# A change to a kernel

A Trainium2 kernel in Tile. Each change is traced through the code before it is run; then its result is given, and at the end why.

## The inputs

From the reference program:

~~~python
kernel_name = 'mk_adj_resnorm_d2_adj_256_fabafa'
def setup_inputs(seed: int = 0):
    np.random.seed(seed)
    _w = jnp.asarray
    def _rec_inputs():
        import jax
        import jax.numpy as jnp
        _gk = jax.random.key(seed)
        x = -0.0002928 + 1 * jax.random.normal(jax.random.fold_in(_gk, 1), (16, 1024, 256), jnp.float32)
        _a = jax.random.bernoulli(jax.random.fold_in(_gk, 2), 0.03125, (1024, 1024))
        _a = jnp.logical_or(_a, jnp.swapaxes(_a, -1, -2))
        _a = jnp.logical_or(_a, jnp.eye(1024, dtype=bool))
        _af = _a.astype(jnp.float32)
        _af = _af * jax.random.uniform(jax.random.fold_in(_gk, 3), (1024, 1024), jnp.float32, 0.05, 5.06092)
        adj = _af
        return x, adj
    x, adj = _rec_inputs()
    def _L0_gnn_setup():
        import jax, jax.numpy as jnp
        import numpy as np
        HEADS = 4
        key = jax.random.key(seed)
        k1, k2, k3 = jax.random.split(key, 3)
        B, N, C = (16, 1024, 256)
        x = jax.random.normal(k1, (B, N, C), dtype=jnp.float32)
        para = jnp.ones((1, C, 32, 32), dtype=jnp.float32)
        adj = jax.random.normal(k2, (N, N), dtype=jnp.float32)
        kv_w = jax.random.normal(k3, (C, 2 * C), dtype=jnp.float32) * 0.02
        return {'x': x, 'para': para, 'adj': adj, 'kv_w': kv_w}
    _L0_gnn_all = _L0_gnn_setup()
    _L0_gnn_in = {k: v for k, v in _L0_gnn_all.items() if k in ('para', 'kv_w', )}
    del _L0_gnn_all
    def _L1_gnn_setup():
        import jax, jax.numpy as jnp
        import numpy as np
        EPS = 1e-05
        def _batchnorm(x, gamma, beta):
            mu = jnp.mean(x, axis=0)
            var = jnp.var(x, axis=0)
            return (x - mu) * jax.lax.rsqrt(var + EPS) * gamma + beta
        key = jax.random.key(seed)
        ks = jax.random.split(key, 4)
        b, n, d, h, o = (32, 2048, 256, 512, 256)
        features = jax.random.normal(ks[0], (b, n, d), dtype=jnp.float32)
        A = jax.random.uniform(ks[1], (n, n), dtype=jnp.float32)
        lim1 = float(np.sqrt(6.0 / (d + h)))
        W1 = jax.random.uniform(ks[2], (h, d), minval=-lim1, maxval=lim1, dtype=jnp.float32)
        b1 = jnp.zeros((h,), jnp.float32)
        lim2 = float(np.sqrt(6.0 / (h + o)))
        W2 = jax.random.uniform(ks[3], (o, h), minval=-lim2, maxval=lim2, dtype=jnp.float32)
        b2 = jnp.zeros((o,), jnp.float32)
        g1 = jnp.ones((h,), jnp.float32)
        be1 = jnp.zeros((h,), jnp.float32)
        g2 = jnp.ones((o,), jnp.float32)
        be2 = jnp.zeros((o,), jnp.float32)
        return {'features': features, 'A': A, 'W1': W1, 'b1': b1, 'g1': g1, 'be1': be1, 'W2': W2, 'b2': b2, 'g2': g2, 'be2': be2}
    _L1_gnn_all = _L1_gnn_setup()
    _L1_gnn_in = {k: v for k, v in _L1_gnn_all.items() if k in ('W1', 'b1', 'g1', 'be1', 'W2', 'b2', 'g2', 'be2', )}
    del _L1_gnn_all
    return {
        "x": x,
        "adj": adj,
        "L0_gnn_para": _L0_gnn_in["para"],
        "L0_gnn_kv_w": _L0_gnn_in["kv_w"],
        "L1_gnn_W1": _L1_gnn_in["W1"],
        "L1_gnn_b1": _L1_gnn_in["b1"],
        "L1_gnn_g1": _L1_gnn_in["g1"],
        "L1_gnn_be1": _L1_gnn_in["be1"],
        "L1_gnn_W2": _L1_gnn_in["W2"],
        "L1_gnn_b2": _L1_gnn_in["b2"],
        "L1_gnn_g2": _L1_gnn_in["g2"],
        "L1_gnn_be2": _L1_gnn_in["be2"],
    }
~~~

## The kernel

This version passes the check below. Parts that the changes do not touch are left out, as marked.

~~~python
from contextlib import ExitStack
import numpy as np
import concourse.bass as bass
import concourse.tile as tile
from concourse import mybir
from concourse.masks import make_identity
from concourse._compat import with_exitstack
F32 = mybir.dt.float32
I32 = mybir.dt.int32
AF = mybir.ActivationFunctionType
ALU = mybir.AluOpType
AX = mybir.AxisListType
PSUM = bass.MemoryType.PSUM
DRAM = bass.MemoryType.DRAM
P = 128
HALF = 512
EPS = 1e-5
DEN_LIMIT = 1e25
@with_exitstack
def general_path(
    ctx: ExitStack,
    tc: tile.TileContext,
# ... lines 23 to 35 left out
):
    nc = tc.nc
    B, N, C = x.shape
    H = 4
    D = C // H
    NCH = N // P
    CC = C // P
    FH = W1.shape[0]
    HC = FH // P
    scale = float((1.0 + 1e-06) / (np.sqrt(D) + 1e-06))
    const = ctx.enter_context(tc.tile_pool(name="g_const", bufs=1))
    small = ctx.enter_context(tc.tile_pool(name="g_small", bufs=4))
    dram = ctx.enter_context(tc.tile_pool(name="g_scratch", bufs=1, space=DRAM))
    ps_s = ctx.enter_context(tc.tile_pool(name="g_ps_s", bufs=2, space=PSUM))
    ps_t = ctx.enter_context(tc.tile_pool(name="g_ps_t", bufs=2, space=PSUM))
    ps_o = ctx.enter_context(tc.tile_pool(name="g_ps_o", bufs=2, space=PSUM))
    def tile_s(name):
        return ps_s.tile([P, N], F32, tag="s", name=name)
    def tile_t(name):
        return ps_t.tile([P, HALF], F32, tag="t", name=name)
    def tile_o(name):
        return ps_o.tile([P, D], F32, tag="o", name=name)
    x1_d = [dram.tile([P, NCH, C], F32, tag=f"x1_{b}", name=f"x1_{b}") for b in range(B)]
    h_d = [dram.tile([P, HC, N], F32, tag=f"h_{b}", name=f"h_{b}") for b in range(B)]
    ident = const.tile([P, P], F32, name="ident")
    make_identity(nc, ident)
    mean_w = const.tile([P, P], F32, name="mean_w")
    nc.gpsimd.memset(mean_w, 1.0 / C)
    ones = const.tile([P, 1], F32, name="ones")
    nc.gpsimd.memset(ones, 1.0)
    mhalf = const.tile([P, NCH], F32, name="mhalf")
    nc.gpsimd.memset(mhalf, -0.5)
    def rsqrt(dst, src, eps):
        n = dst.shape[1]
        if eps:
            nc.gpsimd.tensor_scalar(dst, src, eps, None, ALU.add)
            src = dst
        nc.gpsimd.tensor_tensor(dst, src, mhalf[:, :n], ALU.pow)
    def layernorm(t, name):
        st = small.tile([P, NCH, 6], F32, tag="ln_st", name=f"st_{name}")
        mv = small.tile([P, NCH, 2], F32, tag="ln_mv", name=f"mv_{name}")
        rstd = small.tile([P, NCH], F32, tag="ln_rs", name=f"rs_{name}")
        for n in range(NCH):
            nc.vector.bn_stats(st[:, n, :], t[:, n, :])
            nc.vector.bn_aggr(mv[:, n, :], st[:, n, :])
        rsqrt(rstd, mv[:, :, 1], EPS)
        for n in range(NCH):
            nc.vector.tensor_scalar(
                t[:, n, :], t[:, n, :], mv[:, n, 0:1], rstd[:, n : n + 1], ALU.subtract, ALU.mult
            )
    cols = {}
    def load_columns():
        for name, src, k in (
            ("b1", b1, HC), ("g1", g1, HC), ("be1", be1, HC),
            ("b2", b2, CC), ("g2", g2, CC), ("be2", be2, CC),
        ):
            cols[name] = const.tile([P, k], F32, name=f"col_{name}")
            nc.gpsimd.dma_start(cols[name], src.rearrange("(k p) -> p k", p=P))
    w1T = const.tile([P, CC, FH], F32, name="w1T")
    w2T = const.tile([P, HC, C], F32, name="w2T")
    graph = ExitStack()
    adj_pool = graph.enter_context(tc.tile_pool(name="g_adj", bufs=1))
    adj_s = adj_pool.tile([P, NCH, N], F32, name="adj_s")
    with (
        tc.tile_pool(name="g_l0c", bufs=1) as l0c,
        tc.tile_pool(name="g_xp", bufs=3) as xp,
        tc.tile_pool(name="g_xTp", bufs=2) as xTp,
        tc.tile_pool(name="g_crp", bufs=1) as crp,
        tc.tile_pool(name="g_wgp", bufs=NCH) as wgp,
        tc.tile_pool(name="g_qkv", bufs=2) as qkv,
        tc.tile_pool(name="g_pp", bufs=3) as pp,
        tc.tile_pool(name="g_ptp", bufs=3) as ptp,
    ):
        para_s = l0c.tile([P, CC, N], F32, name="para_s")
        kvw_s = l0c.tile([P, CC, 2 * C], F32, name="kvw_s")
        st = {}
        def load_x(b):
            t = xp.tile([P, NCH, C], F32, tag="x", name=f"x_{b}")
            nc.sync.dma_start(t, x[b].rearrange("(n p) c -> p n c", p=P))
            st[b] = {"x": t}
# ... lines 116 to 120 left out
        def prologue(b):
            s = st[b]
            xt = s["x"]
            steps = []
            def step(f, *a):
                steps.append((f, a))
            def begin():
                s["xT"] = xTp.tile([P, CC, N], F32, tag="xT", name=f"xT_{b}")
                csum = small.tile([P, NCH], F32, tag="csum", name=f"csum_{b}")
                nc.vector.tensor_reduce(csum, xt, AX.X, ALU.add)
                s["ncol"] = small.tile([P, NCH], F32, tag="ncol", name=f"ncol_{b}")
                nc.vector.tensor_scalar(s["ncol"], csum, -1.0 / C, None, ALU.mult)
            def transpose_x(c, half):
                pt = tile_t(f"pxT_{b}_{c}_{half}")
                for j in range(4):
                    nc.tensor.transpose(
                        pt[:, j * P : (j + 1) * P], xt[:, 4 * half + j, c * P : (c + 1) * P], ident
                    )
                nc.vector.tensor_copy(s["xT"][:, c, half * HALF : (half + 1) * HALF], pt)
            def row_means():
                ps = tile_s(f"pcr_{b}")
                for half in range(2):
                    hs = slice(half * HALF, (half + 1) * HALF)
                    for c in range(CC):
                        nc.tensor.matmul(
                            ps[:, hs], mean_w, s["xT"][:, c, hs], start=(c == 0), stop=(c == CC - 1)
                        )
                s["crow"] = crp.tile([P, N], F32, tag="crow", name=f"crow_{b}")
                nc.scalar.copy(s["crow"], ps)
            def weights(n):
                w = wgp.tile([P, N], F32, tag="wg", name=f"wg_{b}_{n}")
                nc.scalar.activation(w, s["crow"], AF.Abs, bias=s["ncol"][:, n : n + 1])
                nc.scalar.activation(w, w, AF.Tanh, scale=0.5)
                nc.vector.scalar_tensor_tensor(
                    w, w, 1.0, adj_s[:, n, :], op0=ALU.subtract, op1=ALU.mult
                )
                s["wg", n] = w
            def graph_mm(c, part):
                if part == 0:
                    s["pg"] = tile_s(f"pg_{b}_{c}")
                    if c == 0:
                        s["qT"] = qkv.tile([P, CC, N], F32, tag="qT", name=f"qT_{b}")
                ps = s["pg"]
                for n in range(4 * part, 4 * part + 4):
                    for half in range(2):
                        hs = slice(half * HALF, (half + 1) * HALF)
                        nc.tensor.matmul(
                            ps[:, hs], xt[:, n, c * P : (c + 1) * P], s["wg", n][:, hs],
                            start=(n == 0), stop=(n == NCH - 1),
                        )
                if part == 1:
                    q = s["qT"][:, c, :]
                    nc.vector.scalar_tensor_tensor(
                        q, ps, -scale, para_s[:, c, :], op0=ALU.mult, op1=ALU.mult
                    )
                    nc.scalar.activation(q, q, AF.Relu)
            def keys(kc):
                if kc == 0:
                    s["kT"] = qkv.tile([P, CC, N], F32, tag="kT", name=f"kT_{b}")
                ps = tile_s(f"pk_{b}_{kc}")
                for c in range(CC):
                    for half in range(2):
                        hs = slice(half * HALF, (half + 1) * HALF)
                        nc.tensor.matmul(
                            ps[:, hs], kvw_s[:, c, kc * P : (kc + 1) * P], s["xT"][:, c, hs],
                            start=(c == 0), stop=(c == CC - 1),
                        )
                nc.scalar.copy(s["kT"][:, kc, :], ps)
            def values(pair):
                if pair == 0:
                    s["v"] = qkv.tile([P, NCH, C], F32, tag="v", name=f"v_{b}")
                pt = tile_t(f"pv_{b}_{pair}")
                for j in range(2):
                    n = 2 * pair + j
# ... lines 195 to 213 left out
            for c in range(CC):
                for part in range(2):
                    step(graph_mm, c, part)
            return steps
        units = [(b, h, n) for b in range(B) for h in range(H) for n in range(NCH)]
        A = {}
        def scores(i):
            b, h, n = units[i]
            r = slice((h % 2) * D, (h % 2) * D + D)
            qT, kT = st[b]["qT"], st[b]["kT"]
            ps = tile_s(f"ps_{i}")
            for half in range(2):
                hs = slice(half * HALF, (half + 1) * HALF)
                nc.tensor.matmul(
                    ps[:, hs], qT[r, h // 2, n * P : (n + 1) * P], kT[r, h // 2, hs],
                    start=True, stop=True,
                )
            nmax = small.tile([P, 1], F32, tag="nmax", name=f"nmax_{i}")
            nc.vector.tensor_reduce(nmax, ps, AX.X, ALU.max, negate=True)
            p = pp.tile([P, N], F32, tag="p", name=f"p_{i}")
            den = small.tile([P, 1], F32, tag="den", name=f"den_{i}")
            nc.scalar.activation(p, ps, AF.Exp, bias=nmax, scale=1.0, accum_out=den)
            rden = small.tile([P, 1], F32, tag="rden", name=f"rden_{i}")
            nc.vector.reciprocal(rden, den)
            A[i] = {"p": p, "rden": rden}
        def transpose_p(i):
            p = A[i]["p"]
            pT = ptp.tile([P, NCH, P], F32, tag="pT", name=f"pT_{i}")
            for half in range(2):
                pt = tile_t(f"ppT_{i}_{half}")
                for j in range(4):
                    m = 4 * half + j
# ... lines 246 to 249 left out
                if half == 0:
                    nc.vector.tensor_copy(dst, pt)
                else:
                    nc.scalar.copy(dst, pt)
            A[i]["pT"] = pT
        def outputs(i):
            b, h, n = units[i]
            s, a = st[b], A.pop(i)
            po = tile_o(f"po_{i}")
            hs = slice(h * D, (h + 1) * D)
            for m in range(NCH):
                nc.tensor.matmul(
                    po, a["pT"][:, m, :], s["v"][:, m, hs], start=(m == 0), stop=(m == NCH - 1)
                )
            xs = s["x"][:, n, hs]
            nc.vector.scalar_tensor_tensor(xs, po, a["rden"], xs, op0=ALU.mult, op1=ALU.add)
            if h == H - 1 and n == NCH - 1:
                layernorm(s["x"], f"l0_{b}")
                nc.gpsimd.dma_start(x1_d[b], s["x"])
                del st[b]
# ... lines 270 to 293 left out
    def transpose_weights(src, dst, rows, colsn, pool):
        t = pool.tile([P, rows // P, colsn], F32, name=f"wl_{rows}")
        nc.sync.dma_start(t, src.rearrange("(r p) c -> p r c", p=P))
        for c in range(colsn // P):
            pt = tile_t(f"pw_{rows}_{c}")
            for r in range(rows // P):
                nc.tensor.transpose(pt[:, r * P : (r + 1) * P], t[:, r, c * P : (c + 1) * P], ident)
            nc.vector.tensor_copy(dst[:, c, :], pt[:, :rows])
    bn1_st = const.tile([P, HC, 2 * B, 6], F32, name="bn1_st")
    bn2_st = const.tile([P, CC, 2 * B, 6], F32, name="bn2_st")
    with (
        tc.tile_pool(name="g_wl", bufs=1) as wl,
        tc.tile_pool(name="g_ah", bufs=1) as ah,
        tc.tile_pool(name="g_x1p", bufs=3) as x1p,
        tc.tile_pool(name="g_aggp", bufs=2) as aggp,
        tc.tile_pool(name="g_hp", bufs=2) as hp,
    ):
        transpose_weights(W1, w1T, FH, C, wl)
        transpose_weights(W2, w2T, C, FH, wl)
        rows = ah.tile([P, NCH], F32, name="rows")
        diag = ah.tile([P, NCH], F32, name="diag")
        deg = ah.tile([P, NCH], F32, name="deg")
        dinv = ah.tile([P, NCH], F32, name="dinv")
        scr = ah.tile([P, P], F32, name="scr")
        ahT = ah.tile([P, NCH, N], F32, name="ahT")
        for n in range(NCH):
# ... lines 320 to 324 left out
            nc.vector.tensor_reduce(rows[:, n : n + 1], adj_s[:, n, :], AX.X, ALU.add)
        pcol = tile_o("pcol")
        for m in range(NCH):
            for n in range(NCH):
                nc.tensor.matmul(
                    pcol[:, m : m + 1], adj_s[:, n, m * P : (m + 1) * P], ones,
                    start=(n == 0), stop=(n == NCH - 1),
                )
# ... lines 333 to 337 left out
        for m in range(NCH):
            for half in range(2):
                pt = tile_t(f"pah_{m}_{half}")
                for j in range(4):
                    nc.tensor.transpose(
# ... lines 343 to 348 left out
        def aggregate(b):
            xt = x1p.tile([P, NCH, C], F32, tag="x1", name=f"x1l_{b}")
            nc.sync.dma_start(xt, x1_d[b])
            t = aggp.tile([P, CC, N], F32, tag="agg", name=f"agg_{b}")
            for c in range(CC):
                ps = tile_s(f"pagg_{b}_{c}")
                for m in range(NCH):
                    for half in range(2):
                        hs = slice(half * HALF, (half + 1) * HALF)
                        nc.tensor.matmul(
                            ps[:, hs], xt[:, m, c * P : (c + 1) * P], ahT[:, m, hs],
# ... lines 360 to 363 left out
        def linear1(b):
            t = agg.pop(b)
            ht = hp.tile([P, HC, N], F32, tag="h", name=f"hw_{b}")
            for k in range(HC):
                ps = tile_s(f"ph_{b}_{k}")
                for c in range(CC):
                    for half in range(2):
                        hs = slice(half * HALF, (half + 1) * HALF)
                        nc.tensor.matmul(
                            ps[:, hs], w1T[:, c, k * P : (k + 1) * P], t[:, c, hs],
# ... lines 374 to 387 left out
    def batchnorm_coeffs(stats, gamma, k, name):
        mv = const.tile([P, k, 2], F32, name=f"{name}_mv")
        sg = const.tile([P, k], F32, name=f"{name}_sg")
        for j in range(k):
            nc.vector.bn_aggr(mv[:, j, :], stats[:, j].rearrange("p a s -> p (a s)"))
        rsqrt(sg, mv[:, :, 1], EPS)
        nc.vector.tensor_mul(sg, sg, gamma)
        return mv, sg
    with tc.tile_pool(name="g_o2p", bufs=1) as o2p:
        o2T = [
            o2p.tile([P, CC, N], F32, tag=f"o2_{b}", name=f"o2_{b}") for b in range(B)
        ]
        with tc.tile_pool(name="g_hl", bufs=3) as hl:
            mv1, sg1 = batchnorm_coeffs(bn1_st, cols["g1"], HC, "bn1")
            for b in range(B):
                ht = hl.tile([P, HC, N], F32, tag="hl", name=f"hl_{b}")
# ... lines 404 to 412 left out
                for c in range(CC):
                    ps = tile_s(f"po2_{b}_{c}")
                    for k in range(HC):
                        for half in range(2):
                            hs = slice(half * HALF, (half + 1) * HALF)
                            nc.tensor.matmul(
                                ps[:, hs], w2T[:, k, c * P : (c + 1) * P], ht[:, k, hs],
# ... lines 420 to 429 left out
        with tc.tile_pool(name="g_fin", bufs=4) as fin:
            mv2, sg2 = batchnorm_coeffs(bn2_st, cols["g2"], CC, "bn2")
            for b in range(B):
                xt = fin.tile([P, NCH, C], F32, tag="xf", name=f"xf_{b}")
# ... lines 434 to 440 left out
                for pair in range(NCH // 2):
                    pt = tile_t(f"pf_{b}_{pair}")
                    for j in range(2):
                        n = 2 * pair + j
# ... lines 445 to 471 left out
):
    nc = tc.nc
    B, N, C = x.shape
    H = 4
    D = C // H
    NCH = N // P
    CC = C // P
    FH = W1.shape[0]
    HC = FH // P
    scale = float((1.0 + 1e-06) / (np.sqrt(D) + 1e-06))
    const = ctx.enter_context(tc.tile_pool(name="const", bufs=1))
    small = ctx.enter_context(tc.tile_pool(name="small", bufs=4))
    dram = ctx.enter_context(tc.tile_pool(name="scratch", bufs=1, space=DRAM))
    ps_s = ctx.enter_context(tc.tile_pool(name="ps_s", bufs=2, space=PSUM))
    ps_t = ctx.enter_context(tc.tile_pool(name="ps_t", bufs=2, space=PSUM))
    ps_o = ctx.enter_context(tc.tile_pool(name="ps_o", bufs=2, space=PSUM))
    def tile_s(name):
        return ps_s.tile([P, N], F32, tag="s", name=name)
    def tile_t(name):
        return ps_t.tile([P, HALF], F32, tag="t", name=name)
    def tile_o(name):
        return ps_o.tile([P, HALF], F32, tag="o", name=name)
    x1_d = [dram.tile([P, NCH, C], F32, tag=f"x1_{b}", name=f"x1_{b}") for b in range(B)]
    c_d = [dram.tile([1, N], F32, tag=f"c_{b}", name=f"c_{b}") for b in range(B)]
    den_d = [dram.tile([2, HALF], F32, tag=f"den_{g}", name=f"den_{g}") for g in range(B * H)]
    h_d = [dram.tile([P, HC, N], F32, tag=f"h_{b}", name=f"h_{b}") for b in range(B)]
    ident = const.tile([P, P], F32, name="ident")
    make_identity(nc, ident)
    ones = const.tile([P, D], F32, name="ones")
    nc.gpsimd.memset(ones, 1.0)
    mhalf = const.tile([P, NCH], F32, name="mhalf")
    nc.gpsimd.memset(mhalf, -0.5)
    def rsqrt(dst, src, eps):
        n = dst.shape[1]
        if eps:
            nc.gpsimd.tensor_scalar(dst, src, eps, None, ALU.add)
            src = dst
        nc.gpsimd.tensor_tensor(dst, src, mhalf[:, :n], ALU.pow)
    def layernorm(t, name):
        st = small.tile([P, NCH, 6], F32, tag="ln_st", name=f"st_{name}")
        mv = small.tile([P, NCH, 2], F32, tag="ln_mv", name=f"mv_{name}")
        rstd = small.tile([P, NCH], F32, tag="ln_rs", name=f"rs_{name}")
        for n in range(NCH):
            nc.vector.bn_stats(st[:, n, :], t[:, n, :])
            nc.vector.bn_aggr(mv[:, n, :], st[:, n, :])
        rsqrt(rstd, mv[:, :, 1], EPS)
        for n in range(NCH):
            nc.vector.tensor_scalar(
                t[:, n, :], t[:, n, :], mv[:, n, 0:1], rstd[:, n : n + 1], ALU.subtract, ALU.mult
            )
    cols = {}
    def load_columns():
        for name, src, k in (
            ("b1", b1, HC), ("g1", g1, HC), ("be1", be1, HC),
            ("b2", b2, CC), ("g2", g2, CC), ("be2", be2, CC),
        ):
            cols[name] = const.tile([P, k], F32, name=f"col_{name}")
            nc.gpsimd.dma_start(cols[name], src.rearrange("(k p) -> p k", p=P))
    graph = ExitStack()
    adj_pool = graph.enter_context(tc.tile_pool(name="adj", bufs=1))
    adj_s = adj_pool.tile([P, NCH, N], F32, name="adj_s")
    with (
        tc.tile_pool(name="l0c", bufs=1) as l0c,
        tc.tile_pool(name="xp", bufs=3) as xp,
        tc.tile_pool(name="xTp", bufs=1) as xTp,
        tc.tile_pool(name="crp", bufs=1) as crp,
        tc.tile_pool(name="wgp", bufs=NCH) as wgp,
        tc.tile_pool(name="qkv", bufs=2) as qkv,
        tc.tile_pool(name="pp", bufs=4) as pp,
        tc.tile_pool(name="accp", bufs=2) as accp,
        tc.tile_pool(name="rdp", bufs=1) as rdp,
        tc.tile_pool(name="op", bufs=2) as op,
    ):
        para_s = l0c.tile([P, CC, N], F32, name="para_s")
        kvw_s = l0c.tile([P, CC, 2 * C], F32, name="kvw_s")
        r_all = l0c.tile([P, B * H, 4, 2], F32, name="r_all")
        st = {}
        def load_x(b):
            t = xp.tile([P, NCH, C], F32, tag="x", name=f"x_{b}")
            nc.sync.dma_start(t, x[b].rearrange("(n p) c -> p n c", p=P))
            st[b] = {"x": t}
# ... lines 553 to 557 left out
        def prologue(b):
            s = st[b]
            xt = s["x"]
            first, steps, side = [], [], []
            def step(f, *a):
                steps.append((f, a))
            def begin():
                s["xT"] = xTp.tile([P, CC, N], F32, tag="xT", name=f"xT_{b}")
                csum = small.tile([P, NCH], F32, tag="csum", name=f"csum_{b}")
                nc.vector.tensor_reduce(csum, xt, AX.X, ALU.add)
                s["ccol"] = small.tile([P, NCH], F32, tag="ccol", name=f"ccol_{b}")
                nc.vector.tensor_scalar(s["ccol"], csum, 1.0 / C, None, ALU.mult)
                ncol = small.tile([P, NCH], F32, tag="ncol", name=f"ncol_{b}")
                nc.vector.tensor_scalar(ncol, csum, -1.0 / C, None, ALU.mult)
                nc.sync.dma_start(c_d[b].rearrange("o (n p) -> p (o n)", p=P), ncol)
                s["crow"] = crp.tile([P, N], F32, tag="crow", name=f"crow_{b}")
                nc.sync.dma_start(s["crow"], c_d[b][0].partition_broadcast(P))
            def transpose_x(c, half):
                if c == 0 and half == 0:
                    begin()
                pt = tile_t(f"pxT_{b}_{c}_{half}")
                for j in range(4):
                    nc.tensor.transpose(
                        pt[:, j * P : (j + 1) * P], xt[:, 4 * half + j, c * P : (c + 1) * P], ident
                    )
                nc.vector.tensor_copy(s["xT"][:, c, half * HALF : (half + 1) * HALF], pt)
            def weights_abs(n):
                w = wgp.tile([P, N], F32, tag="wg", name=f"wg_{b}_{n}")
                nc.scalar.activation(w, s["crow"], AF.Abs, bias=s["ccol"][:, n : n + 1])
                s["wg", n] = w
            def weights_tanh(n):
                w = s["wg", n]
                nc.scalar.activation(w, w, AF.Tanh, scale=0.5)
                nc.vector.scalar_tensor_tensor(
                    w, w, 1.0, adj_s[:, n, :], op0=ALU.subtract, op1=ALU.mult
                )
            def graph_mm(c, half, part):
                if part == 0:
                    s["pg"] = tile_t(f"pg_{b}_{c}_{half}")
                    if c == 0 and half == 0:
                        s["qT"] = qkv.tile([P, CC, N], F32, tag="qT", name=f"qT_{b}")
                ps = s["pg"]
                hs = slice(half * HALF, (half + 1) * HALF)
                for n in (2 * part, 2 * part + 1):
                    nc.tensor.matmul(
                        ps, xt[:, n, c * P : (c + 1) * P], s["wg", n][:, hs],
                        start=(n == 0), stop=(n == NCH - 1),
                    )
                if part == 3:
                    q = s["qT"][:, c, hs]
                    nc.vector.scalar_tensor_tensor(
                        q, ps, -scale, para_s[:, c, hs], op0=ALU.mult, op1=ALU.mult
                    )
                    nc.scalar.activation(q, q, AF.Relu)
            def keys(kc, half):
                if kc == 0 and half == 0:
                    s["kT"] = qkv.tile([P, CC, N], F32, tag="kT", name=f"kT_{b}")
                ps = tile_t(f"pk_{b}_{kc}_{half}")
                hs = slice(half * HALF, (half + 1) * HALF)
                for c in range(CC):
                    nc.tensor.matmul(
                        ps, kvw_s[:, c, kc * P : (kc + 1) * P], s["xT"][:, c, hs],
                        start=(c == 0), stop=(c == CC - 1),
                    )
                nc.scalar.copy(s["kT"][:, kc, hs], ps)
            def values(pair):
                if pair == 0:
                    s["v"] = qkv.tile([P, NCH, C], F32, tag="v", name=f"v_{b}")
                pt = tile_t(f"pv_{b}_{pair}")
                for j in range(2):
                    n = 2 * pair + j
                    for c in range(CC):
                        nc.tensor.matmul(
                            pt[:, j * C : (j + 1) * C], s["xT"][:, c, n * P : (n + 1) * P],
                            kvw_s[:, c, C : 2 * C], start=(c == 0), stop=(c == CC - 1),
                        )
                nc.vector.tensor_copy(
                    s["v"][:, 2 * pair : 2 * pair + 2, :].rearrange("p n c -> p (n c)"), pt
                )
            for c in range(CC):
                for half in range(2):
                    first.append((transpose_x, (c, half)))
            for i in range(4):
                step(values, i)
                step(keys, i // 2, i % 2)
            for c in range(CC):
                for half in range(2):
                    for part in range(4):
                        step(graph_mm, c, half, part)
            for n in range(NCH):
                side.append((weights_abs, (n,)))
                side.append((weights_tanh, (n,)))
            return first, steps, side
        PAIRS = H // 2
        units = [
            (b, pr, qh, m) for b in range(B) for pr in range(PAIRS) for qh in range(2)
            for m in range(NCH)
        ]
        PER = PAIRS * 2 * NCH
        A = {}
        G = {}
        def scores(i):
            b, pr, qh, m = units[i]
            qT, kT = st[b]["qT"], st[b]["kT"]
            ps = tile_s(f"ps_{i}")
            for hd in range(2):
                r = slice(hd * D, (hd + 1) * D)
                nc.tensor.matmul(
                    ps[:, hd * HALF : (hd + 1) * HALF], kT[r, pr, m * P : (m + 1) * P],
                    qT[r, pr, qh * HALF : (qh + 1) * HALF], start=True, stop=True,
                )
            p = pp.tile([P, N], F32, tag="p", name=f"p_{i}")
            nc.scalar.activation(p, ps, AF.Exp)
            A[i] = p
        def outputs(i):
            b, pr, qh, m = units[i]
            s, p = st[b], A.pop(i)
            if m == 0:
                G[b, pr, qh] = {
                    "po": tile_o(f"po_{i}"),
                    "acc": accp.tile([P, N], F32, tag="acc", name=f"acc_{i}"),
                }
            g = G[b, pr, qh]
            for hd in range(2):
                h = 2 * pr + hd
                nc.tensor.matmul(
                    g["po"][hd * D : (hd + 1) * D, :], s["v"][:, m, h * D : (h + 1) * D],
                    p[:, hd * HALF : (hd + 1) * HALF], start=(m == 0), stop=(m == NCH - 1),
                )
            if m == 0:
                g["p0"] = p
            elif m == 1:
                nc.vector.tensor_add(g["acc"], g.pop("p0"), p)
            else:
                nc.vector.tensor_add(g["acc"], g["acc"], p)
        def normalise(b, pr, qh):
            g = G[b, pr, qh]
            k = (b * PAIRS + pr) * 2 + qh
            den = tile_t(f"den_{k}")
            for hd in range(2):
                nc.tensor.matmul(
                    den[hd * D : (hd + 1) * D, :], ones,
                    g["acc"][:, hd * HALF : (hd + 1) * HALF], start=True, stop=True,
                )
            row = rdp.tile([P, HALF], F32, tag="drow", name=f"drow_{k}")
            nc.scalar.copy(row, den)
            for hd in range(2):
                nc.sync.dma_start(den_d[k][hd : hd + 1, :], row[hd * D : hd * D + 1, :])
            col = small.tile([P, 4, 2], F32, tag="dcol", name=f"dcol_{k}")
            for hd in range(2):
                nc.sync.dma_start(
                    col[:, :, hd], den_d[k][hd : hd + 1, :].rearrange("o (n p) -> p (o n)", p=P)
                )
            nc.vector.reciprocal(r_all[:, k], col)
            g["oT"] = op.tile([P, HALF], F32, tag="oT", name=f"oT_{k}")
            nc.scalar.copy(g["oT"], g["po"])
        def residual(b, pr, qh):
            g, s = G.pop((b, pr, qh)), st[b]
            k = (b * PAIRS + pr) * 2 + qh
            pt = tile_t(f"poT_{k}")
            for j in range(4):
                nc.tensor.transpose(
                    pt[:, j * P : (j + 1) * P], g["oT"][:, j * P : (j + 1) * P], ident
                )
            o = rdp.tile([P, 4, 2, D], F32, tag="o", name=f"o_{k}")
            nc.vector.tensor_mul(
                o, pt.rearrange("p (n h d) -> p n h d", h=2, d=D),
                r_all[:, k].unsqueeze(3).to_broadcast([P, 4, 2, D]),
            )
            xs = s["x"][:, 4 * qh : 4 * qh + 4, pr * P : (pr + 1) * P]
            nc.gpsimd.tensor_tensor(xs, xs, o.rearrange("p n h d -> p n (h d)"), ALU.add)
            if pr == PAIRS - 1 and qh == 1:
                layernorm(s["x"], f"l0_{b}")
                nc.gpsimd.dma_start(x1_d[b], s["x"])
                del st[b]
        def run(fs, k):
            for f, a in fs[:k]:
                f(*a)
            del fs[:k]
        BURST = 2
        bursts = [range(i, i + BURST) for i in range(0, len(units), BURST)]
        PERB = PER // BURST
        with tc.manual_schedule(engines={mybir.EngineType.PE}):
            load_x(1)
            first, steps, side = prologue(0)
            run(first, 4)
            while steps:
                run(side, 4)
                run(steps, 2)
            next_first, next_steps, next_side = prologue(1)
            run(next_first, 4)
            full, cols64 = {}, {}
            def back(j):
                run(cols64.get(j, []), 9)
                for i in bursts[j]:
                    outputs(i)
                b, pr, qh, m = units[bursts[j][-1]]
                if m == NCH - 1:
                    cols64.setdefault(j + 1, []).append((normalise, (b, pr, qh)))
                    full.setdefault(j + 5, []).append((residual, (b, pr, qh)))
            for j in range(len(bursts)):
                b, u = j // PERB, j % PERB
                for i in bursts[j]:
                    scores(i)
                if u == 0:
                    steps, side = next_steps, next_side
                    next_first, next_steps, next_side = [], [], []
                run(full.get(j, []), 9)
                if u == 5 and b + 2 < B:
                    load_x(b + 2)
                    next_first, next_steps, next_side = prologue(b + 2)
                run(side, 3)
                run(steps, 1 + u % 2)
                if u >= 10:
                    run(next_first, 1)
                if u == PERB - 1:
                    run(steps, 99)
                if j:
                    back(j - 1)
            j = len(bursts)
            back(j - 1)
            for k in range(j, j + 6):
                run(cols64.get(k, []), 9)
                run(full.get(k, []), 9)
        top = l0c.tile([P, 2], F32, name="top")
        nc.vector.tensor_reduce(top[:, 0:1], r_all, AX.XYZ, ALU.max)
        nc.vector.tensor_reduce(top[:, 1:2], r_all, AX.XYZ, ALU.min)
        nc.vector.tensor_scalar(top[:, 0:1], top[:, 0:1], DEN_LIMIT, None, ALU.is_le)
        nc.vector.tensor_scalar(top[:, 1:2], top[:, 1:2], 1.0 / DEN_LIMIT, None, ALU.is_ge)
        pgood = tile_o("pgood")
        nc.tensor.matmul(pgood[0:1, 0:2], ones[:, 0:1], top, start=True, stop=True)
        good = l0c.tile([1, 1], F32, name="good")
        nc.vector.tensor_reduce(good, pgood[0:1, 0:2], AX.X, ALU.add)
        goodi = l0c.tile([1, 1], I32, name="goodi")
        nc.vector.tensor_copy(goodi, good)
        nc.gpsimd.dma_start(good_d, goodi)
    wt = ctx.enter_context(tc.tile_pool(name="wt", bufs=1, side="right"))
    w1T = wt.tile([P, CC, FH], F32, name="w1T")
    w2T = wt.tile([P, HC, C], F32, name="w2T")
    def transpose_weights(src, dst, rows, colsn, pool):
        t = pool.tile([P, rows // P, colsn], F32, name=f"wl_{rows}")
        nc.sync.dma_start(t, src.rearrange("(r p) c -> p r c", p=P))
        for c in range(colsn // P):
            pt = tile_t(f"pw_{rows}_{c}")
            for r in range(rows // P):
                nc.tensor.transpose(pt[:, r * P : (r + 1) * P], t[:, r, c * P : (c + 1) * P], ident)
            nc.vector.tensor_copy(dst[:, c, :], pt[:, :rows])
    bn1_st = const.tile([P, HC, 2 * B, 6], F32, name="bn1_st")
    bn2_st = const.tile([P, CC, 2 * B, 6], F32, name="bn2_st")
    with (
        tc.tile_pool(name="wl", bufs=1) as wl,
        tc.tile_pool(name="ah", bufs=1) as ah,
        tc.tile_pool(name="x1p", bufs=3) as x1p,
        tc.tile_pool(name="aggp", bufs=2) as aggp,
        tc.tile_pool(name="hp", bufs=2) as hp,
    ):
        transpose_weights(W1, w1T, FH, C, wl)
        transpose_weights(W2, w2T, C, FH, wl)
        rows = ah.tile([P, NCH], F32, name="rows")
        diag = ah.tile([P, NCH], F32, name="diag")
        deg = ah.tile([P, NCH], F32, name="deg")
        dinv = ah.tile([P, NCH], F32, name="dinv")
        scr = ah.tile([P, P], F32, name="scr")
        ahT = ah.tile([P, NCH, N], F32, name="ahT")
        for n in range(NCH):
            blk = adj_s[:, n, n * P : (n + 1) * P]
            nc.vector.tensor_add(blk, blk, ident)
            nc.vector.scalar_tensor_tensor(
                scr, blk, 1.0, ident, op0=ALU.mult, op1=ALU.mult, accum_out=diag[:, n : n + 1]
            )
            nc.vector.tensor_reduce(rows[:, n : n + 1], adj_s[:, n, :], AX.X, ALU.add)
        pcol = tile_o("pcol")
        for m in range(NCH):
            for n in range(NCH):
                nc.tensor.matmul(
                    pcol[:, m : m + 1], adj_s[:, n, m * P : (m + 1) * P], ones[:, 0:1],
                    start=(n == 0), stop=(n == NCH - 1),
                )
        nc.vector.tensor_add(deg, pcol[:, :NCH], rows)
        nc.vector.tensor_sub(deg, deg, diag)
        rsqrt(dinv, deg, 0.0)
        for n in range(NCH):
            nc.vector.tensor_scalar(adj_s[:, n, :], adj_s[:, n, :], dinv[:, n : n + 1], None, ALU.mult)
        for m in range(NCH):
            for half in range(2):
                pt = tile_t(f"pah_{m}_{half}")
                for j in range(4):
                    nc.tensor.transpose(
                        pt[:, j * P : (j + 1) * P], adj_s[:, 4 * half + j, m * P : (m + 1) * P], ident
                    )
                nc.vector.tensor_scalar(
                    ahT[:, m, half * HALF : (half + 1) * HALF], pt, dinv[:, m : m + 1], None, ALU.mult
                )
        agg = {}
        def aggregate(b):
            xt = x1p.tile([P, NCH, C], F32, tag="x1", name=f"x1l_{b}")
            nc.sync.dma_start(xt, x1_d[b])
            t = aggp.tile([P, CC, N], F32, tag="agg", name=f"agg_{b}")
            for c in range(CC):
                ps = tile_s(f"pagg_{b}_{c}")
                for m in range(NCH):
                    for half in range(2):
                        hs = slice(half * HALF, (half + 1) * HALF)
                        nc.tensor.matmul(
                            ps[:, hs], xt[:, m, c * P : (c + 1) * P], ahT[:, m, hs],
# ... lines 863 to 866 left out
        def linear1(b):
            t = agg.pop(b)
            ht = hp.tile([P, HC, N], F32, tag="h", name=f"hw_{b}")
            for k in range(HC):
                ps = tile_s(f"ph_{b}_{k}")
                for c in range(CC):
                    for half in range(2):
                        hs = slice(half * HALF, (half + 1) * HALF)
                        nc.tensor.matmul(
                            ps[:, hs], w1T[:, c, k * P : (k + 1) * P], t[:, c, hs],
# ... lines 877 to 890 left out
    def batchnorm_coeffs(stats, gamma, beta, k, name):
        mv = const.tile([P, k, 2], F32, name=f"{name}_mv")
        sg = const.tile([P, k], F32, name=f"{name}_sg")
        sh = const.tile([P, k], F32, name=f"{name}_sh")
        for j in range(k):
            nc.vector.bn_aggr(mv[:, j, :], stats[:, j].rearrange("p a s -> p (a s)"))
        rsqrt(sg, mv[:, :, 1], EPS)
        nc.vector.tensor_mul(sg, sg, gamma)
        nc.vector.tensor_mul(sh, mv[:, :, 0], sg)
        nc.vector.tensor_sub(sh, beta, sh)
        return sg, sh
    with (
        tc.tile_pool(name="o2p", bufs=1) as o2p,
        tc.tile_pool(name="fin", bufs=3) as fin,
    ):
        o2T = [
            o2p.tile([P, CC, N], F32, tag=f"o2_{b}", name=f"o2_{b}") for b in range(B)
        ]
        xf = {}
        def load_x1(b):
            xf[b] = fin.tile([P, NCH, C], F32, tag="xf", name=f"xf_{b}")
            nc.sync.dma_start(xf[b], x1_d[b])
        with tc.tile_pool(name="hl", bufs=2) as hl:
            sg1, sh1 = batchnorm_coeffs(bn1_st, cols["g1"], cols["be1"], HC, "bn1")
            for b in range(B):
                ht = hl.tile([P, HC, N], F32, tag="hl", name=f"hl_{b}")
# ... lines 917 to 922 left out
                for c in range(CC):
                    ps = tile_s(f"po2_{b}_{c}")
                    for k in range(HC):
                        for half in range(2):
                            hs = slice(half * HALF, (half + 1) * HALF)
                            nc.tensor.matmul(
                                ps[:, hs], w2T[:, k, c * P : (c + 1) * P], ht[:, k, hs],
# ... lines 930 to 942 left out
        def residual2(b):
# ... lines 944 to 949 left out
            st = small.tile([P, NCH, 6], F32, tag="ln_st", name=f"st_l1_{b}")
            mv = small.tile([P, NCH, 2], F32, tag="ln_mv", name=f"mv_l1_{b}")
            for pair in range(NCH // 2):
                pt = tile_t(f"pf_{b}_{pair}")
                for j in range(2):
                    n = 2 * pair + j
# ... lines 956 to 965 left out
            rstd = small.tile([P, NCH], F32, tag="ln_rs", name=f"rs_l1_{b}")
            rsqrt(rstd, mv[:, :, 1], EPS)
            nmr = small.tile([P, NCH], F32, tag="ln_nm", name=f"nm_l1_{b}")
# ... lines 969 to 972 left out
        def finish(b, rstd, nmr):
            xt = xf.pop(b)
            for n in range(NCH):
                nc.scalar.activation(
                    xt[:, n, :], xt[:, n, :], AF.Identity,
                    bias=nmr[:, n : n + 1], scale=rstd[:, n : n + 1],
                )
            nc.gpsimd.dma_start(out[b].rearrange("(n p) c -> p n c", p=P), xt)
        before = None
        for b in range(B):
            if b not in xf:
                load_x1(b)
            now = residual2(b)
            if before is not None:
                finish(b - 1, *before)
            before = now
        finish(B - 1, *before)
def kernel_body(tc: tile.TileContext, *args):
    with tc.tile_pool(name="flag", bufs=1, space=DRAM) as flag:
        good_d = flag.tile([1, 1], I32, name="good_d")
        fast_path(tc, *args, good_d)
        good = tc.nc.values_load(good_d[0:1, 0:1], min_val=0, max_val=2 * P)
        with tc.If(good < 2 * P):
            general_path(tc, *args)
_INS = [
# ... lines 998 to 1000 left out
_OUTS = [((16, 1024, 256), "float32")]
def kernel(**inputs):
# ... lines 1003 to 1009 left out
    for name in _INS:
        a = _np.ascontiguousarray(inputs[name])
        arrays[f"in_{name}_dram"] = a
        args.append(nc.dram_tensor(f"in_{name}_dram", a.shape, _mybir.dt.from_np(a.dtype), kind="ExternalInput").ap())
    for i, (shape, dtype) in enumerate(_OUTS):
        dt = _mybir.dt.from_np(_np.dtype(dtype))
        args.append(nc.dram_tensor(f"out_{i}_dram", shape, dt, kind="ExternalOutput").ap())
# ... lines 1017 to 1021 left out
~~~

## The check

Each version is built for the chip and then run in the instruction-level simulator with its race detector on. The run must end, and the outputs must be finite and agree with the reference within bounds. A version can fail by a data race, a semaphore race, a deadlock, NaN or inf, wrong values, a read of memory that it has not written, or a refusal by the build. The simulator fills memory that was never written with NaN and refuses most reads of bytes that still belong to an earlier tile. Tile gives a tile its slot at its first write; tiles of one tag take their slots in the order in which the code first writes them, while other ready work may be reordered; a deadlock over slots is found when the kernel is built.

## Change 1, to the kernel above

~~~diff
--- before.py
+++ after.py
@@ -660,12 +660,14 @@
             b, pr, qh, m = units[i]
             qT, kT = st[b]["qT"], st[b]["kT"]
             ps = tile_s(f"ps_{i}")
-            for hd in range(2):
-                r = slice(hd * D, (hd + 1) * D)
-                nc.tensor.matmul(
-                    ps[:, hd * HALF : (hd + 1) * HALF], kT[r, pr, m * P : (m + 1) * P],
-                    qT[r, pr, qh * HALF : (qh + 1) * HALF], start=True, stop=True,
-                )
+            for kh in range(2):
+                for hd in range(2):
+                    r = slice(hd * D, (hd + 1) * D)
+                    ks = slice(m * P + kh * D, m * P + (kh + 1) * D)
+                    nc.tensor.matmul(
+                        ps[kh * D : (kh + 1) * D, hd * HALF : (hd + 1) * HALF], kT[r, pr, ks],
+                        qT[r, pr, qh * HALF : (qh + 1) * HALF], start=True, stop=True,
+                    )
             p = pp.tile([P, N], F32, tag="p", name=f"p_{i}")
             nc.scalar.activation(p, ps, AF.Exp)
             A[i] = p
@@ -674,33 +676,43 @@
             s, p = st[b], A.pop(i)
             if m == 0:
                 G[b, pr, qh] = {
-                    "po": tile_o(f"po_{i}"),
+                    "po": [tile_o(f"po_{i}_{kh}") for kh in range(2)],
                     "acc": accp.tile([P, N], F32, tag="acc", name=f"acc_{i}"),
                 }
             g = G[b, pr, qh]
             for hd in range(2):
                 h = 2 * pr + hd
-                nc.tensor.matmul(
-                    g["po"][hd * D : (hd + 1) * D, :], s["v"][:, m, h * D : (h + 1) * D],
-                    p[:, hd * HALF : (hd + 1) * HALF], start=(m == 0), stop=(m == NCH - 1),
-                )
+                for kh in range(2):
+                    r = slice(kh * D, (kh + 1) * D)
+                    nc.tensor.matmul(
+                        g["po"][kh][hd * D : (hd + 1) * D, :], s["v"][r, m, h * D : (h + 1) * D],
+                        p[r, hd * HALF : (hd + 1) * HALF], start=(m == 0), stop=(m == NCH - 1),
+                    )
             if m == 0:
                 g["p0"] = p
             elif m == 1:
                 nc.vector.tensor_add(g["acc"], g.pop("p0"), p)
             else:
                 nc.vector.tensor_add(g["acc"], g["acc"], p)
+            if m == NCH - 1:
+                k = (b * PAIRS + pr) * 2 + qh
+                g["oT"] = op.tile([P, HALF], F32, tag="oT", name=f"oT_{k}")
+                nc.scalar.copy(g["oT"], g["po"][0])
+                nc.vector.tensor_add(g["oT"], g["po"][1], g["oT"])
         def normalise(b, pr, qh):
             g = G[b, pr, qh]
             k = (b * PAIRS + pr) * 2 + qh
-            den = tile_t(f"den_{k}")
+            den = [tile_t(f"den_{k}_{kh}") for kh in range(2)]
             for hd in range(2):
-                nc.tensor.matmul(
-                    den[hd * D : (hd + 1) * D, :], ones,
-                    g["acc"][:, hd * HALF : (hd + 1) * HALF], start=True, stop=True,
-                )
+                for kh in range(2):
+                    r = slice(kh * D, (kh + 1) * D)
+                    nc.tensor.matmul(
+                        den[kh][hd * D : (hd + 1) * D, :], ones[r, :],
+                        g["acc"][r, hd * HALF : (hd + 1) * HALF], start=True, stop=True,
+                    )
             row = rdp.tile([P, HALF], F32, tag="drow", name=f"drow_{k}")
-            nc.scalar.copy(row, den)
+            nc.scalar.copy(row, den[0])
+            nc.vector.tensor_add(row, den[1], row)
             for hd in range(2):
                 nc.sync.dma_start(den_d[k][hd : hd + 1, :], row[hd * D : hd * D + 1, :])
             col = small.tile([P, 4, 2], F32, tag="dcol", name=f"dcol_{k}")
@@ -709,8 +721,6 @@
                     col[:, :, hd], den_d[k][hd : hd + 1, :].rearrange("o (n p) -> p (o n)", p=P)
                 )
             nc.vector.reciprocal(r_all[:, k], col)
-            g["oT"] = op.tile([P, HALF], F32, tag="oT", name=f"oT_{k}")
-            nc.scalar.copy(g["oT"], g["po"])
         def residual(b, pr, qh):
             g, s = G.pop((b, pr, qh)), st[b]
             k = (b * PAIRS + pr) * 2 + qh
@@ -746,38 +756,37 @@
                 run(steps, 2)
             next_first, next_steps, next_side = prologue(1)
             run(next_first, 4)
-            full, cols64 = {}, {}
+            full, quarter = {}, {}
             def back(j):
-                run(cols64.get(j, []), 9)
                 for i in bursts[j]:
                     outputs(i)
                 b, pr, qh, m = units[bursts[j][-1]]
                 if m == NCH - 1:
-                    cols64.setdefault(j + 1, []).append((normalise, (b, pr, qh)))
-                    full.setdefault(j + 5, []).append((residual, (b, pr, qh)))
+                    quarter.setdefault(j + 2, []).append((normalise, (b, pr, qh)))
+                    full.setdefault(j + 4, []).append((residual, (b, pr, qh)))
             for j in range(len(bursts)):
                 b, u = j // PERB, j % PERB
                 for i in bursts[j]:
                     scores(i)
+                run(quarter.get(j, []), 9)
                 if u == 0:
                     steps, side = next_steps, next_side
                     next_first, next_steps, next_side = [], [], []
-                run(full.get(j, []), 9)
                 if u == 5 and b + 2 < B:
                     load_x(b + 2)
                     next_first, next_steps, next_side = prologue(b + 2)
                 run(side, 3)
-                run(steps, 1 + u % 2)
-                if u >= 10:
-                    run(next_first, 1)
-                if u == PERB - 1:
-                    run(steps, 99)
+                if u % 2:
+                    run(full.get(j, []), 9)
+                    run(steps, 3)
+                    if u >= 9:
+                        run(next_first, 1)
                 if j:
                     back(j - 1)
             j = len(bursts)
             back(j - 1)
             for k in range(j, j + 6):
-                run(cols64.get(k, []), 9)
+                run(quarter.get(k, []), 9)
                 run(full.get(k, []), 9)
         top = l0c.tile([P, 2], F32, name="top")
         nc.vector.tensor_reduce(top[:, 0:1], r_all, AX.XYZ, ALU.max)
~~~

### Trace

1. The diff, hunk by hunk.
 - `scores`: two K=64, M=128 matmuls become four K=64, M=64 ones, split by `kh` over partitions of `ps`. Tag `s`, two banks per tile.
 - `outputs`: `po` becomes two tag `o` tiles. Contraction is split by `kh`. `oT` (tag `oT`) is now written at m == 7 by a ScalarE copy and a VectorE add.
 - `normalise`: `den` becomes two tag `t` tiles. `row` is a copy plus an add. The old `oT` lines go.
 - Schedule: `cols64` becomes `quarter`, run after the scores of burst j at the key j+2. `residual` moves from j+5 to j+4. Steps run three at a time on odd `u`, and `next_first` runs from u = 9 on odd `u`. The flush `run(steps, 99)` goes.

2. PSUM space. `ps_s` has 2 slots of [128,1024] fp32, 4 KiB each, so 4 banks. `ps_t` has 2 slots of one bank, and so has `ps_o`. The total is 8 banks, unchanged, so tags `t` and `o` have exactly two slots each.

3. `scores` operands. For hd=1, kh=0, m=3, `kT[64:128, pr, 384:448]` is a [64,64] stationary operand and `qT[64:128, pr, ...]` is [64,512]. The output is `ps[0:64, 512:1024]`, one bank. Could two row tiles write one bank at once? The Trainium skill's PSUM page says different row tiles must not, while different column tiles may. Bank `hd` receives only row tile `hd*64`, in column tiles 0 and 64. Each write has `start=True` on its own two quadrants, so neither clears the other's bits. All 128 x 1024 elements are written before `AF.Exp`. Closed by `ps[kh * D : (kh + 1) * D, hd * HALF : ...]`.

4. `outputs` operands. Row tile `kh` writes only `po[kh]`, and `hd` chooses the partitions. At m=0 `start` is set for each bank and half; at m=3 it is clear; at m=7 `stop` is set. Stationary `s["v"][r, ...]` and moving `p[r, ...]` share partitions. The sum over both halves is the old contraction over 128 keys.

5. Tag `o` slots. A group takes both slots at m=0. The next group's m=0 matmuls need both back. Who frees them? `nc.scalar.copy(g["oT"], g["po"][0])` and `nc.vector.tensor_add(g["oT"], g["po"][1], g["oT"])`, traced in the m=7 call, before the next group. These wait only for matmuls already queued and for an `oT` slot. `op` has two slots; the group two back has had its `residual` traced. For example, groups end at bursts 3, 7, 11; their copies are traced at j = 4, 8, 12 and their residuals at 7, 11, 15, so at most one earlier `oT` is live. The add has a single PSUM input, which is legal.

6. `normalise` operands. `ones[r, :]` is [64,64] and `g["acc"][r, ...]` is [64,512]; bank `den[kh]` sees only row tile `kh`. `row` is den[0] plus den[1]. Values are right provided both tiles get slots, which leads to the next question.

7. Does anything hold a tag `t` slot across a call to `normalise`? `graph_mm` does: `s["pg"] = tile_t(...)` at part 0, read only at `if part == 3`. Between those steps one of two slots is held.

8. The list for a batch: four `values` and four `keys` interleaved are steps 0 to 7. Then 4 (c, half) combinations x 4 parts give steps 8 to 23: (0,0) is 8–11, (0,1) is 12–15, (1,0) is 16–19, (1,1) is 20–23. PER = 2*2*8 = 32 and PERB = 16. Three steps run at each odd u:
 - u=1: 0–2; u=3: 3–5; u=5: 6–8; u=7: 9–11.
 - u=9: 12–14; u=11: 15–17; u=13: 18–20; u=15: 21–23.
 All 24 finish at u=15, so the removed flush is not missed. The 16 `side` entries, three per burst, end at u=5 before step 8, so the `wg` keys exist.

9. `normalise` times. Bursts 3, 7, 11 and 15 end with m=7, handled in `back(j-1)` one iteration later. Keys j+2 are 5, 9, 13 and 17 (u=1 of the next batch). Residual keys are 7, 11, 15 and 19, all odd, so `if u % 2` drops none.

10. Slots at each `normalise`, which precedes that burst's steps:
 - u=5: steps 0–5 done, no `pg` open; two slots available.
 - u=9: step 11 done at u=7, (0,0) closed; fine.
 - u=13: steps 16 and 17 ran at u=11, so `pg` for (1,0) has parts 0 and 1 written; parts 2 and 3 are steps 18 and 19, run later in u=13. One slot is held.
 - u=17 (u=1): step 23 ran at u=15, closed.

11. The case j=13, batch 0. `steps` is the list of `prologue(1)`, taken at j=0, so the counts hold for the very first batch in the loop. `run(quarter.get(j, []), 9)` calls `normalise(0, 1, 0)`. The order of matmuls is hd=0: den[0], den[1]; then hd=1: den[0], den[1]. The first takes the remaining `t` slot once the u=11 `next_first` transpose is copied out. The second needs a slot for `den[1]`. The slots are held by `pg_1_1_0` and by `den_2_0`.

12. Can either be freed? `pg_1_1_0` is released after the VectorE read following part 3, and its part 2 and 3 matmuls are traced after these den matmuls. `den_2_0` is released after `nc.scalar.copy(row, den[0])`, which needs the hd=1 matmul into den[0], also behind the blocked matmul. Might the scheduler advance graph matmuls? The block is `with tc.manual_schedule(engines={mybir.EngineType.PE})`, which fixes the PE order as written, so the blocked den[1] matmul stands ahead of both releases. The old code took only one `t` tile in `normalise`, so it fitted beside an open `pg`.

13. Remaining places. `residual` at u=11 takes one `t` tile beside the open (0,1), and `transpose_x` takes one beside an open `pg`; both fit. x slots: the l0 residual of batch b comes at u=3 of batch b+1, before `load_x` at u=5. `pgood` and `pcol` use one `o` tile each.

14. Weighing. Operands, banks and values close. The tag `t` cycle in steps 11 and 12 is met on the first batch and depends on no timing, only on PE order. The forecast is a deadlock over PSUM slots, most likely found when the kernel is built.

Verdict before the run: it deadlocks (chance of passing: 4 in 100).

### Result

The version deadlocked.

~~~text
DeadlockException: Deadlock detected!
Tile x_3_1328 (needed by I-1329, InstDMACopy from kernel.py::551) is waiting for a slot of tag 'x' of pool 'xp' (bufs=3); all of that tag's slots are held by x_0_233, x_1_252, x_2_647.
Tile wg_2_0_1070 (needed by I-1071, InstActivation from kernel.py::586) is waiting for a slot of tag 'wg' of pool 'wgp' (bufs=8); all of that tag's slots are held by wg_1_0_455, wg_1_1_459, wg_1_2_477, wg_1_3_525, wg_1_4_529, wg_1_5_557, wg_1_6_599, wg_1_7_603.
Tile den_2_1_945 (needed by I-947, InstMatmult from kernel.py::709) is waiting for a slot of tag 't' of pool 'ps_t' (bufs=2); all of that tag's slots are held by den_2_0_944, pg_1_1_0_882.
If the tiles on a line above must be live at the same time, raise bufs= for their tag or give some of them another tag.
  line 1026, in kernel: with _tile.TileContext(nc) as tc:
~~~

## Trying a fix

Step 11 found this fault: at j=13, `den_2_1_945` needs a slot of tag `t`, whose two are held by `den_2_0_944` and `pg_1_1_0_882`. The x and wg lines are queued behind that blocked matmul. A repair must keep only one `den` tile live.

~~~diff
--- before.py
+++ after.py
@@ -703,15 +703,17 @@
             g = G[b, pr, qh]
             k = (b * PAIRS + pr) * 2 + qh
-            den = [tile_t(f"den_{k}_{kh}") for kh in range(2)]
-            for hd in range(2):
-                for kh in range(2):
-                    r = slice(kh * D, (kh + 1) * D)
+            row = rdp.tile([P, HALF], F32, tag="drow", name=f"drow_{k}")
+            for kh in range(2):
+                r = slice(kh * D, (kh + 1) * D)
+                den = tile_t(f"den_{k}_{kh}")
+                for hd in range(2):
                     nc.tensor.matmul(
-                        den[kh][hd * D : (hd + 1) * D, :], ones[r, :],
+                        den[hd * D : (hd + 1) * D, :], ones[r, :],
                         g["acc"][r, hd * HALF : (hd + 1) * HALF], start=True, stop=True,
                     )
-            row = rdp.tile([P, HALF], F32, tag="drow", name=f"drow_{k}")
-            nc.scalar.copy(row, den[0])
-            nc.vector.tensor_add(row, den[1], row)
+                if kh == 0:
+                    nc.scalar.copy(row, den)
+                else:
+                    nc.vector.tensor_add(row, den, row)
             for hd in range(2):
                 nc.sync.dma_start(den_d[k][hd : hd + 1, :], row[hd * D : hd * D + 1, :])
~~~

Both `hd` matmuls of `kh` 0 now precede `kh` 1, so the copy into `row` frees the one slot beside the open `pg`, without any later matmul. PSUM stays at 8 banks, and the sum is unchanged. The copy needs only the `drow` slot, which earlier DMAs free. The open risk is a second fault in the new schedule or in the 64-row matmuls that the deadlock hid; recounted slots of x, wg, o, oT and acc all close. Chance of passing: 88 in 100.

The patched version passed the check.

The run confirms that letting `kh` 0 be copied into `row` before `kh` 1 needs a slot ends the deadlock, and the check found no second fault; the patched version was not run on a chip. The patch cures the fault for the check. Where a `pg` is open, the matmuls of `kh` 1 now wait for that copy. "A repair must keep only one `den` tile live" is too strong: step 10 shows calls with both slots free.

## Why change 1 failed

The rule is a count of slots against the written PE order: a function that needs two tiles of a two-slot tag at once cannot run while another tile of that tag is open, if that tile's last matmul comes later in the order. It comes from the code, where `tc.manual_schedule` fixes the PE order, and from the message. Before the change `normalise` took a single `den` tile, which fitted beside an open `pg`.

On a chip. The build stops while the instructions are being ordered, so no program exists and nothing reaches a chip.

The trace in hindsight. Steps 7 to 12 decided it, and they hold: the open `pg` at u=13, the two `den` tiles and the two slots agree with the message. Step 12 took the meaning of `manual_schedule` from its name; the deadlock bears that out. The doubts closed on `ps` banks, `po` slots and values in steps 3 to 5 could not be tested by the version that deadlocked. The patched version keeps those lines and passes, which settles them for the check.

To carry over. When a change makes a function hold more tiles of one tag at once, list every tile of that tag still open at each call under the fixed engine order, counting the step schedule burst by burst. If these tiles together need more slots than the tag has, check that a slot can be freed without an instruction that stands behind the waiting one.
